# A change to a kernel

A Trainium2 kernel in Tile for eight cores. Each change is traced through the code before it is run; then its result is given, and at the end why.

## The inputs

From the reference program:

~~~python
kernel_name = 'mk_conv_preact_d2_conv_nchw256_49dd4a'
~~~

The reference program's inputs, by name, type and shape, before any split over the cores:

~~~text
x: bfloat16 [8, 256, 56, 56]
L0_conv_weight: bfloat16 [256, 2304]
L1_conv_qkv_w: bfloat16 [768, 256]
L1_conv_proj_w: bfloat16 [256, 512]
L1_conv_bn_gamma: bfloat16 [256]
L1_conv_bn_beta: bfloat16 [256]
L1_conv_bn_mean: bfloat16 [256]
L1_conv_bn_var: bfloat16 [256]
~~~

## The kernel

This version passes the check below.

~~~python
import numpy as np
import ml_dtypes
from concourse import mybir, bass
from concourse.libnrt import PhysicalAddress, logical_to_physical_core_id
import concourse.replica_groups as rg
BF = mybir.dt.bfloat16
F32 = mybir.dt.float32
A = mybir.AluOpType
AF = mybir.ActivationFunctionType
ET = mybir.EngineType
NCORE = 8
TOK = 3136
H = 56
NW = 196
def input_shard_spec():
    return {"x": (("core_a", "core_b", "hbm"), None, None, None)}
def _consts():
    p = np.arange(128)
    win, i, j = p // 16, (p // 4) % 4, p % 4
    same = win[:, None] == win[None, :]
    near = (abs(i[:, None] - i[None, :]) <= 2) & (abs(j[:, None] - j[None, :]) <= 2)
    ident = np.eye(128)
    pool = (same & near) * 0.04
    h4 = (p % 32) // 8
    hm = (h4[:, None] == (np.arange(32) // 8)[None, :]) * 1.0
    h16 = p // 8
    e = np.zeros((128, 2, 32))
    for gg in range(2):
        e[p, gg, gg * 16 + h16] = 1.0
    sel = np.zeros((128, 2, 2, 2, 128))
    for s in range(2):
        for gg in range(2):
            for hf in range(2):
                sel[32 * (2 * s + hf) + 16 * gg + h16, s, gg, hf, p] = 1.0
    ind = (win[:, None] == np.arange(8)[None, :]) * 1.0
    bf = np.concatenate([ident / 2, ident / 2, ident / 2, -ident / 2, ident, pool, hm, e.reshape(128, -1), sel.reshape(128, -1), ind, -ident], 1)
    gmat = (p[:, None] // 8 == p[None, :] // 8) / 8.0
    part = np.concatenate([gmat * (3 / 7), gmat / TOK], 1)
    eps = np.tile(np.array([1e-5, 1e-15]), (128, 1))
    f32 = np.concatenate([gmat, eps, part], 1)
    return bf.astype(ml_dtypes.bfloat16), f32.astype(np.float32)
def kernel(tc, ins, outs):
    nc = tc.nc
    V, S, G, T = nc.vector, nc.scalar, nc.gpsimd, nc.tensor
    PSUM = bass.MemoryType.PSUM
    cb_np, cf_np = _consts()
    cb_d = nc.inline_tensor(cb_np, name="cb")
    cf_d = nc.inline_tensor(cf_np, name="cf")
    out_v = outs[0].rearrange("b (t p) h w -> p b t (h w)", p=128)
    vfix = float(0.04 / np.float32(ml_dtypes.bfloat16(0.04)))
    CH = 256
    chunks = [(2784, 128, 2816, 2912)] + [(t, CH, t, t + CH) for t in range(0, 2816, CH)] + [(2880, CH, 2912, 3136)]
    nch = len(chunks)
    groups = [(0, 8), (8, 16), (16, 24), (24, 32), (32, 39), (39, 44), (44, 51), (51, 56)]
    send_at = [max(k for k, c in enumerate(chunks) if c[2] < 224 * -(-b // 4) and c[3] > 224 * (a // 4)) for a, b in groups]
    with tc.tile_pool(name="const", bufs=1) as cp:
        rcv = [cp.tile([128, 7, 2, (b - a) * 56], BF, name=f"rcv{k}") for k, (a, b) in enumerate(groups)]
        osb = [cp.tile([128, 2, (b - a) * 56], BF, name=f"osb{k}") for k, (a, b) in enumerate(groups)]
        shared = [t[:] for t in rcv]
        S.add_instruction(mybir.InstLoadActFuncSet(act_func_set_id=6, name=nc.get_next_instruction_name(), engine=ET.Activation, ins=[], outs=[]))
        cb = cp.tile([128, cb_np.shape[1]], BF, name="cbt")
        cf = cp.tile([128, cf_np.shape[1]], F32, name="cft")
        half2, halfpm = cb[:, 0:256], cb[:, 256:512]
        ident, IP = cb[:, 512:640], cb[:, 512:768]
        Pm = cb[:, 640:768]
        hm = cb[:, 768:800]
        Em = cb[:, 800:864].rearrange("p (g m) -> p g m", g=2)
        Sel = cb[:, 864:1888].rearrange("p (s g h m) -> p s g h m", s=2, g=2, h=2)
        ind = cb[:, 1888:1896]
        nident = cb[:, 1896:2024]
        gmat, gpart, gsum = cf[:, 0:128], cf[:, 130:258], cf[:, 258:386]
        eps_gn, eps_den = cf[:, 128:129], cf[:, 129:130]
        qkvT = cp.tile([128, 2, 768], BF, name="qkvT")
        projT = cp.tile([128, 4, 256], BF, name="projT")
        bias = cp.tile([128, 2], F32, name="bias")
        nbias = cp.tile([128, 2], F32, name="nbias")
        x1w = cp.tile([128, 2, TOK], BF, name="x1w")
        vbd = [cp.tile([128, 2, 4, 512], BF, name=f"vbd{i}") for i in range(2)]
        qbd_all = cp.tile([128, 2, 4, 4, CH], BF, name="qbd")
        qbd = [qbd_all[:, i] for i in range(2)]
        flat = [t[:].rearrange("p a b c -> p (a b c)") for t in rcv]
        vin = [flat[h].rearrange("p (j r t) -> p j r t", j=4, r=56) for h in range(2)]
        eo = [flat[2 + h][:, 0:3360].rearrange("p (e r t) -> p e r t", e=2, r=56) for h in range(2)]
        with (
            tc.tile_pool(name="p1", bufs=1) as p1,
            tc.tile_pool(name="ptmp", bufs=3) as ptmp,
            tc.tile_pool(name="ps", bufs=2, space=PSUM) as ps,
            tc.tile_pool(name="pm", bufs=3, space=PSUM) as pmp,
            tc.manual_schedule(engines={ET.PE, ET.Activation, ET.DVE, ET.Pool}),
        ):
            xs = p1.tile([128, 2, TOK], BF, name="xs")
            wsb = qbd_all[:].rearrange("p i c g t -> p (i c g t)")[:, 0:4608].rearrange("p (t f) -> p t f", t=2)
            qsb = p1.tile([128, 6, 256], BF, name="qsb")
            pw = p1.tile([128, 2, 512], BF, name="pw")
            bn = p1.tile([128, 4, 2], BF, name="bn")
            convT = p1.tile([128, 2, 12, 256], BF, name="convT")
            xv = ins["x"][0].rearrange("(t p) h w -> p t (h w)", p=128)
            wv = ins["L0_conv_weight"].rearrange("(t p) f -> p t f", p=128)
            HX = 1792
            nc.sync.dma_start(out=xs[:, 0, 0:HX], in_=xv[:, 0, 0:HX])
            nc.sync.dma_start(out=xs[:, 1, 0:HX], in_=xv[:, 1, 0:HX])
            nc.sync.dma_start(out=cb[:, 0:640], in_=cb_d[:, 0:640])
            nc.sync.dma_start(out=xs[:, 0, HX:], in_=xv[:, 0, HX:])
            nc.sync.dma_start(out=xs[:, 1, HX:], in_=xv[:, 1, HX:])
            nc.sync.dma_start(out=wsb[:, 0, 0:1152], in_=wv[:, 0, 0:1152])
            nc.sync.dma_start(out=cf[:], in_=cf_d[:, :])
            nc.sync.dma_start(out=wsb[:, 0, 1152:], in_=wv[:, 0, 1152:])
            nc.sync.dma_start(out=wsb[:, 1], in_=wv[:, 1])
            for q, nm in enumerate(["gamma", "beta", "mean", "var"]):
                nc.sync.dma_start(out=bn[:, q, :], in_=ins[f"L1_conv_bn_{nm}"].rearrange("(t p) -> p t", p=128))
            nc.sync.dma_start(out=cb[:, 640:], in_=cb_d[:, 640:])
            qv = ins["L1_conv_qkv_w"].rearrange("(g h t d) c -> t g h d c", g=2, h=16, t=3)
            for t in range(3):
                for g in range(2):
                    nc.sync.dma_start(out=qsb[:, t * 2 + g, :], in_=qv[t, g])
            nc.sync.dma_start(out=pw[:], in_=ins["L1_conv_proj_w"].rearrange("(t p) f -> p t f", p=128))
            for h in range(2):
                G.memset(eo[h][:, 0, :, 0:1], 0.0)
                G.memset(eo[h][:, 1, :, 28:29], 0.0)
            def group_sums(*terms, early=False):
                pg = pmp.tile([128, 2, 512], F32, name="pge", tag="m")[:, 0] if early else ps.tile([128, 512], F32, name="pg", tag="s")
                for n, (w, me) in enumerate(terms):
                    T.matmul(pg[:, 0:2], lhsT=w, rhs=me, start=n == 0, stop=n == len(terms) - 1)
                return pg
            def rstd(pg, nm):
                gm = cp.tile([128, 2], F32, name=f"gm{nm}")
                V.tensor_copy(gm[:], pg[:, 0:2])
                nv = cp.tile([128, 1], F32, name=f"nv{nm}")
                V.scalar_tensor_tensor(nv[:], gm[:, 0:1], gm[:, 0:1], gm[:, 1:2], op0=A.mult, op1=A.subtract)
                lv = cp.tile([128, 1], F32, name=f"lv{nm}")
                S.activation(lv[:], nv[:], AF.Ln, bias=eps_gn, scale=-1.0)
                rn = cp.tile([128, 2], F32, name=f"rn{nm}")
                S.activation(rn[:, 0:1], lv[:], AF.Exp, scale=-0.5)
                return gm, rn
            def finish(gm, rn):
                V.scalar_tensor_tensor(rn[:, 1:2], gm[:, 0:1], -1.0, rn[:, 0:1], op0=A.mult, op1=A.mult)
                return rn
            def aggregate(stats, nm):
                mv = cp.tile([128, 2], F32, name=f"mv{nm}")
                V.bn_aggr(mv[:], stats)
                V.scalar_tensor_tensor(mv[:, 1:2], mv[:, 0:1], mv[:, 0:1], mv[:, 1:2], op0=A.mult, op1=A.add)
                return mv
            wtap = wsb.rearrange("p o (c y x) -> p o y x c", y=3, x=3)
            def conv_weights(kh, y, oh):
                pt = ps.tile([128, 512], F32, name="pt", tag="s")
                g = [wtap[:, oh, y, x, kh * 128:(kh + 1) * 128] for x in range(3)]
                T.matmul(pt[:, 384:512], lhsT=g[2], rhs=ident, start=True, stop=True)
                T.matmul(pt[:, 0:128], lhsT=g[0], rhs=ident, start=True, stop=True)
                T.matmul(pt[:, 128:384], lhsT=g[0], rhs=half2, start=True, stop=False)
                T.matmul(pt[:, 128:384], lhsT=g[1], rhs=halfpm, start=False, stop=False)
                T.matmul(pt[:, 128:384], lhsT=g[2], rhs=half2, start=False, stop=True)
                S.activation(
                    convT[:, kh, 4 * y:4 * y + 4, oh * 128:(oh + 1) * 128],
                    pt[:].rearrange("p (j o) -> p j o", j=4), AF.Copy,
                )
            def normalise(h, r0, r1, engs, parts=(0, 1)):
                src = xs[:, h, r0 * 56:r1 * 56].rearrange("p (r t e) -> p e r t", t=28, e=2)
                for e in parts:
                    dst = eo[h][:, e, r0:r1, 1 - e:29 - e]
                    if engs[e] is V:
                        V.tensor_scalar(dst, src[:, 1 - e], rn1[h][:, 0:1], rn1[h][:, 1:2], op0=A.mult, op1=A.add)
                    else:
                        S.activation(dst, src[:, 1 - e], AF.Identity, bias=rn1[h][:, 1:2], scale=rn1[h][:, 0:1])
            def transform(h, r0, r1, j, eng):
                ev, od = eo[h][:, 0, r0:r1], eo[h][:, 1, r0:r1]
                a, b, op = (
                    (ev[:, :, 0:28], ev[:, :, 1:29], A.subtract),
                    (od[:, :, 0:28], ev[:, :, 1:29], A.add),
                    (ev[:, :, 1:29], od[:, :, 0:28], A.subtract),
                    (od[:, :, 0:28], od[:, :, 1:29], A.subtract),
                )[j]
                eng.tensor_tensor(vin[h][:, j, r0:r1], a, b, op=op)
            def prepare(r0, r1):
                for h in range(2):
                    normalise(h, r0, r1, (S, S))
                    for j in range(4):
                        transform(h, r0, r1, j, V if j < 2 else G)
            st1 = p1.tile([128, 2, 7, 6], F32, name="st1")
            sq = p1.tile([128, 2, 2], F32, name="sq")
            scr = flat[4][:, 0:HX]
            def act_stats(n, a, b):
                S.activation(scr[:, 0:b - a], xs[:, 1, a:b], AF.Copy, accum_out=sq[:, n, 0:1])
                S.activation(scr[:, 0:b - a], xs[:, 1, a:b], AF.Square, accum_out=sq[:, n, 1:2])
            def warm(n):
                pw_ = pmp.tile([128, 2, 512], F32, name="pwarm", tag="m")
                for _ in range(n):
                    T.matmul(pw_[:, 0, 0:448], lhsT=xs[:, 0, 0:128], rhs=xs[:, 0, 0:448], start=True, stop=True)
            warm(12)
            act_stats(0, 0, 1344)
            act_stats(1, 2688, TOK)
            for k in range(4):
                V.bn_stats(st1[:, 0, k], xs[:, 0, k * 448:(k + 1) * 448])
            V.bn_stats(st1[:, 1, 3], xs[:, 1, 1344:HX])
            for k in range(4, 7):
                V.bn_stats(st1[:, 0, k], xs[:, 0, k * 448:(k + 1) * 448])
            me0 = aggregate(st1[:, 0], "a0")
            G.tensor_tensor(sq[:, 0], sq[:, 0], sq[:, 1], op=A.add)
            conv_weights(0, 1, 0)
            pg0 = group_sums((gmat, me0[:]), early=True)
            conv_weights(0, 0, 0)
            V.bn_stats(st1[:, 1, 4], xs[:, 1, HX:HX + 448])
            V.bn_stats(st1[:, 1, 5], xs[:, 1, HX + 448:2688])
            g0 = rstd(pg0, "a0")
            me1 = aggregate(st1[:, 1, 3:6], "a1")
            conv_weights(0, 2, 0)
            pg1 = group_sums((gsum, sq[:, 0]), (gpart, me1[:]), early=True)
            rn1 = [finish(*g0)]
            conv_weights(1, 1, 0)
            g1 = rstd(pg1, "a1")
            normalise(0, 0, 9, (V, V))
            rn1.append(finish(*g1))
            conv_weights(1, 0, 0)
            normalise(1, 0, 9, (V, S))
            conv_weights(1, 2, 0)
            for j in (0, 3, 1, 2):
                for h in range(2):
                    transform(h, 0, 9, j, G if j == 2 else V)
            bnf = p1.tile([128, 4, 2], F32, name="bnf")
            V.tensor_copy(bnf[:], bn[:])
            lb = p1.tile([128, 2], F32, name="lb")
            S.activation(lb[:], bnf[:, 3, :], AF.Ln, bias=eps_gn)
            inv = p1.tile([128, 2], F32, name="inv")
            S.activation(inv[:], lb[:], AF.Exp, scale=-0.5)
            V.tensor_tensor(inv[:], inv[:], bnf[:, 0, :], op=A.mult)
            mi = p1.tile([128, 2], F32, name="mi")
            V.tensor_tensor(mi[:], bnf[:, 2, :], inv[:], op=A.mult)
            V.tensor_tensor(bias[:], bnf[:, 1, :], mi[:], op=A.subtract)
            pws = p1.tile([128, 2, 4, 4, 32], BF, name="pws")
            def later_weights(k):
                if k == 1:
                    for t in range(2):
                        V.tensor_scalar(
                            pws[:, t].rearrange("p c g m -> p g c m"),
                            pw[:, t].rearrange("p (g c m) -> p g c m", g=4, c=4),
                            inv[:, t:t + 1], None, op0=A.mult,
                        )
                if k == 7:
                    pt = ps.tile([128, 4, 2, 128], BF, name="ptp", tag="s")
                    for c in range(4):
                        for oh in range(2):
                            T.transpose(pt[:, c, oh], pws[:, oh, c].rearrange("p g m -> p (g m)"), ident)
                    S.activation(projT[:].rearrange("p c o -> p (c o)"), pt[:].rearrange("p c t o -> p (c t o)"), AF.Copy)
                if k in (8, 9):
                    kh = k - 8
                    pt = ps.tile([128, 6, 128], BF, name="ptq", tag="s")
                    for q in range(6):
                        T.transpose(pt[:, q], qsb[:, q, kh * 128:(kh + 1) * 128], ident)
                    S.activation(qkvT[:, kh], pt[:].rearrange("p q o -> p (q o)"), AF.Copy)
            def second_stats(t):
                mv = cp.tile([128, 2], F32, name=f"mvb{t}")
                V.bn_aggr(mv[:], st2[:, t])
                me = cp.tile([128, 2], F32, name=f"meb{t}")
                V.tensor_tensor(me[:, 0:1], mv[:, 0:1], bias[:, t:t + 1], op=A.subtract)
                V.scalar_tensor_tensor(me[:, 1:2], me[:, 0:1], me[:, 0:1], mv[:, 1:2], op0=A.mult, op1=A.add)
                return me
            def finish_biased(gm, rn, t):
                V.tensor_tensor(nbias[:, t:t + 1], bias[:, t:t + 1], gm[:, 0:1], op=A.add)
                V.scalar_tensor_tensor(rn[:, 1:2], nbias[:, t:t + 1], -1.0, rn[:, 0:1], op0=A.mult, op1=A.mult)
                return rn
            st2 = p1.tile([128, 2, 7, 6], F32, name="st2")
            for k in range(7):
                if 0 < k < 6:
                    prepare(8 * k + 9, min(8 * k + 17, 56))
                if k < 4:
                    G.memset(([v[:] for v in vbd] + qbd)[k], 0.0)
                for oh in range(2):
                    pm = pmp.tile([128, 2, 512], F32, name="pm", tag="m")
                    m = [pm[:, j // 2, (j % 2) * 224:(j % 2) * 224 + 224] for j in range(4)]
                    seq = [(kh, y) for kh in range(2) for y in (1, 0, 2)]
                    order = [(j, kh, y) for j in (0, 3, 1, 2) for kh, y in seq]
                    for j, kh, y in order:
                        r0 = 1 if (k == 0 and y == 0) else 0
                        r1 = 7 if (k == 6 and y == 2) else 8
                        first, last = (kh, y) == (0, 1), (kh, y) == (1, 2)
                        T.matmul(
                            m[j].rearrange("p (r t) -> p r t", t=28)[:, r0:r1],
                            lhsT=convT[:, kh, y * 4 + j, oh * 128:(oh + 1) * 128],
                            rhs=vin[kh][:, j, 8 * k + r0 + y - 1:8 * k + r1 + y - 1],
                            start=first, stop=last and j in (1, 2),
                        )
                        if last and k == 0 and oh == 0 and j != 2:
                            for kh in range(2):
                                conv_weights(kh, (0, 3, 1).index(j), 1)
                        if last and j in (0, 3):
                            e = 0 if j == 0 else 1
                            T.matmul(
                                m[j].rearrange("p (r t) -> p r t", t=28),
                                lhsT=ident if j == 0 else nident,
                                rhs=xs[:, oh, k * 448:(k + 1) * 448].rearrange("p (r t e) -> p e r t", t=28, e=2)[:, e],
                                start=False, stop=True,
                            )
                    c1 = ptmp.tile([128, 224], F32, name="c1")
                    S.activation(c1[:], m[1], AF.Identity, bias=bias[:, oh:oh + 1])
                    sd = ptmp.tile([128, 2, 224], F32, name="sd")
                    V.tensor_tensor(sd[:, 0], c1[:], m[2], op=A.add)
                    V.tensor_tensor(sd[:, 1], c1[:], m[2], op=A.subtract)
                    dst = x1w[:, oh, k * 448:(k + 1) * 448].rearrange("p (s w i j e) -> p s e i w j", s=2, w=14, i=4, e=2)
                    for e in range(2):
                        for q in range(2):
                            V.tensor_tensor(
                                dst[:, q, e],
                                sd[:, e, q * 112:(q + 1) * 112].rearrange("p (i w j) -> p i w j", i=4, j=2),
                                m[3 * e][:, q * 112:(q + 1) * 112].rearrange("p (i w j) -> p i w j", i=4, j=2),
                                op=A.subtract if e else A.add,
                            )
                    V.bn_stats(st2[:, oh, k], x1w[:, oh, k * 448:(k + 1) * 448])
                    if k == 0 and oh == 0:
                        prepare(9, 17)
                    if k == 6 and oh == 0:
                        mes = [second_stats(0)]
                later_weights(k)
            later_weights(8)
            later_weights(9)
            pgs = [group_sums((gmat, mes[0][:]))]
            warm(7)
            mes.append(second_stats(1))
            g0 = rstd(pgs[0], "b0")
            pgs.append(group_sums((gmat, mes[1][:])))
            warm(4)
            rn2 = [finish_biased(*g0, 0)]
            g1 = rstd(pgs[1], "b1")
            rn2.append(finish_biased(*g1, 1))
            later_weights(7)
            warm(4)
        with (
            tc.tile_pool(name="p2", bufs=2) as p2,
            tc.tile_pool(name="pbig", bufs=3, space=PSUM) as pb,
            tc.tile_pool(name="psml", bufs=2, space=PSUM) as ps,
            tc.collective(replica_groups=[list(range(NCORE))], shared_outs=shared, sems=len(groups)) as cc,
            tc.manual_schedule(engines={ET.PE, ET.Activation, ET.DVE, ET.Pool, ET.SP}),
        ):
            def big(nm):
                return pb.tile([128, 1024], F32, name=nm, tag="b")
            def small(nm):
                return ps.tile([128, 512], F32, name=nm, tag="s")
            st = [dict() for _ in chunks]
            def warm(n):
                pw_ = big("pwarm")
                for _ in range(n):
                    T.matmul(pw_[:, 0:448], lhsT=x1w[:, 0, 0:128], rhs=x1w[:, 0, 0:448], start=True, stop=True)
            def blocks(i):
                return [(b, min(128, chunks[i][1] - 128 * b)) for b in range((chunks[i][1] + 127) // 128)]
            def norm(i):
                t0, n = chunks[i][:2]
                xn = st[i]["xn"] = p2.tile([128, 2, CH], BF, name="xn")
                for t in range(2):
                    V.tensor_scalar(xn[:, t, 0:n], x1w[:, t, t0:t0 + n], rn2[t][:, 0:1], rn2[t][:, 1:2], op0=A.mult, op1=A.add)
            def qkv(i, b):
                if b >= len(blocks(i)):
                    return
                m = blocks(i)[b][1]
                xn = st[i]["xn"]
                if b == 0:
                    st[i]["raw"] = p2.tile([128, 2, 1024], BF, name="raw")
                pq = big("pqkv")
                for kh in range(2):
                    w = xn[:, kh, b * 128:b * 128 + m]
                    T.matmul(pq[0:m, 0:512], lhsT=w, rhs=qkvT[:, kh, 0:512], start=kh == 0, stop=kh == 1)
                    T.matmul(pq[0:m, 512:768], lhsT=w, rhs=qkvT[:, kh, 512:768], start=kh == 0, stop=kh == 1)
                S.activation(st[i]["raw"][0:m, b, 0:768], pq[0:m, 0:768], AF.Copy)
            def relu_k(i):
                m0, nb = blocks(i)[0][1], len(blocks(i))
                kr = st[i]["kr"] = p2.tile([128, 2, 512], BF, name="kr", bufs=3)
                V.tensor_scalar(kr[0:m0, 0:nb, 0:256], st[i]["raw"][0:m0, 0:nb, 256:512], 0.0, None, op0=A.max)
            def pooled(i, b):
                if b >= len(blocks(i)):
                    return
                raw, kr = st[i]["raw"], st[i]["kr"]
                m = blocks(i)[b][1]
                pp = small("pp")
                T.matmul(pp[0:m, :], lhsT=Pm[0:m, 0:m], rhs=raw[0:m, b, 256:768], start=True, stop=True)
                S.activation(raw[0:m, b, 768:1024], pp[0:m, 256:512], AF.Copy, scale=vfix)
                S.activation(kr[0:m, b, 256:512], pp[0:m, 0:256], AF.Relu)
                nb = len(blocks(i))
                if b == nb - 1:
                    for p in range(0, m, 16):
                        nc.sync.dma_start(out=vbd[i % 2][p:p + 16, 0:nb, (p // 16) % 4, :], in_=raw[p:p + 16, 0:nb, 512:1024])
            def q_transposed(i, b):
                if b >= len(blocks(i)):
                    return
                m = blocks(i)[b][1]
                if b == 0:
                    st[i]["qT"] = p2.tile([128, 2, 2, CH], BF, name="qT", bufs=3)
                pq = small("pq")[:].rearrange("p (g s t) -> p g s t", g=2, s=2)
                ipv = IP.rearrange("p (s t) -> p s t", s=2)[0:m, :, 0:m]
                for gg in range(2):
                    T.matmul(pq[:, gg, :, 0:m], lhsT=st[i]["raw"][0:m, b, gg * 128:(gg + 1) * 128], rhs=ipv, start=True, stop=True)
                S.activation(st[i]["qT"][:, :, :, b * 128:b * 128 + m].rearrange("p s g t -> p g s t"), pq[:, :, :, 0:m], AF.Relu)
            def z_sums(i):
                n = chunks[i][1]
                bl = blocks(i)
                nw, nb = bl[0][1] // 16, len(bl)
                pz = small("pz")[:, 0:64].rearrange("p (b g w) -> p b g w", b=2, g=4)
                st[i]["zs"] = zs = p2.tile([128, 4, 2, 8], F32, name="zs")
                for b, m in bl:
                    for g in range(4):
                        T.matmul(pz[:, b, g, 0:nw], lhsT=st[i]["kr"][0:m, b, g * 128:(g + 1) * 128], rhs=ind[0:m, 0:nw], start=True, stop=True)
                S.activation(zs[:, :, 0:nb, 0:nw], pz[:, 0:nb, :, 0:nw].rearrange("p b g w -> p g b w"), AF.Copy)
            def q_z(i, b):
                if b >= len(blocks(i)):
                    return
                zs, m = st[i]["zs"], blocks(i)[b][1]
                if b == 0:
                    st[i]["qz"] = p2.tile([128, 4, CH], BF, name="qz")
                w = slice(b * 128, b * 128 + m)
                G.tensor_tensor(
                    st[i]["qz"][:, :, w].rearrange("p g (w t) -> p g w t", t=16),
                    st[i]["qT"][:, :, :, w].rearrange("p s g (w t) -> p (s g) w t", t=16),
                    zs[:, :, b, 0:m // 16].unsqueeze(3).broadcast_to([128, 4, m // 16, 16]),
                    op=A.mult,
                )
            def denominators(i):
                hn = chunks[i][1] // 2
                pd = small("pd")
                for s in range(2):
                    for hf in range(2):
                        j = 2 * s + hf
                        for gg in range(2):
                            T.matmul(pd[32 * j:32 * j + 32, 0:hn], lhsT=Em[:, gg], rhs=st[i]["qz"][:, 2 * s + gg, hf * hn:(hf + 1) * hn], start=gg == 0, stop=gg == 1, tile_position=(0, 32 * j))
                ld = p2.tile([128, CH // 2], F32, name="ld")
                S.activation(ld[:, 0:hn], pd[:, 0:hn], AF.Ln, bias=eps_den)
                rd = st[i]["rd"] = p2.tile([128, CH // 2], BF, name="rd")
                S.activation(rd[:, 0:hn], ld[:, 0:hn], AF.Exp, scale=-1.0)
            def q_over_den(i):
                n = chunks[i][1]
                hn = n // 2
                pr = big("prd")[:].rearrange("p (s g t) -> p s g t", s=2, g=2)
                for s in range(2):
                    for gg in range(2):
                        for hf in range(2):
                            T.matmul(pr[:, s, gg, hf * hn:(hf + 1) * hn], lhsT=Sel[:, s, gg, hf], rhs=st[i]["rd"][:, 0:hn], start=True, stop=True)
                qn = st[i]["qn"] = p2.tile([128, 4, CH], BF, name="qn")
                V.tensor_tensor(qn[:, :, 0:n], st[i]["qT"][:, :, :, 0:n].rearrange("p s g t -> p (s g) t"), pr[:, :, :, 0:n].rearrange("p s g t -> p (s g) t"), op=A.mult)
            def spread_q(i):
                n, qn = chunks[i][1], st[i]["qn"]
                for c in range(4):
                    eng = nc.sync if i == nch - 2 else nc.scalar if i == nch - 1 and c % 2 else nc.gpsimd
                    eng.dma_start(out=qbd[i % 2][32 * c:32 * c + 32, :, c, 0:n], in_=qn[32 * c:32 * c + 32, :, 0:n])
            def k_t_v(i):
                kv = st[i]["kv"] = p2.tile([128, 2, 32, 32], BF, name="kv", bufs=2)
                for b, m in blocks(i):
                    nr = m // 64
                    pkv = big("pkv")[:].rearrange("p (r c) -> p r c", r=2)
                    for g in range(4):
                        for r in range(nr):
                            for c in range(4):
                                o = g * 128 + c * 32
                                T.matmul(
                                    pkv[32 * c:32 * c + 32, r, g * 128:(g + 1) * 128].rearrange("p (w m) -> p w m", w=4),
                                    lhsT=st[i]["kr"][64 * r:64 * r + 64, b, o:o + 32],
                                    rhs=vbd[i % 2][64 * r:64 * r + 64, b, :, o:o + 32],
                                    start=True, stop=True, tile_position=(64 * r, 32 * c),
                                )
                    V.tensor_tensor(
                        kv[:, b, 0:16 * nr],
                        pkv[:, 0:nr].rearrange("p r (a m) -> p (r a) m", m=32),
                        hm.unsqueeze(1).broadcast_to([128, 16 * nr, 32]),
                        op=A.mult,
                    )
            def q_kv(i):
                n = chunks[i][1]
                pn = big("pn")
                for w in range(n // 16):
                    b, r, w4 = w // 8, (w // 4) % 2, w % 4
                    for g in range(4):
                        T.matmul(
                            pn[32 * g:32 * g + 32, w * 64:(w + 1) * 64].rearrange("p (c t) -> p c t", c=4),
                            lhsT=st[i]["kv"][:, b, r * 16 + g * 4 + w4, :],
                            rhs=qbd[i % 2][:, g, :, w * 16:(w + 1) * 16],
                            start=True, stop=True, tile_position=(0, 32 * g),
                        )
                att = st[i]["att"] = p2.tile([128, 4, CH], BF, name="att")
                S.activation(
                    att[:, :, 0:n].rearrange("p c (w t) -> p c w t", t=16),
                    pn[:, 0:4 * n].rearrange("p (w c t) -> p c w t", c=4, t=16),
                    AF.Copy,
                )
            def project(i):
                c0, n, ta, tb = chunks[i]
                py = small("py")[:].rearrange("p (o t) -> p o t", o=2)
                for oh in range(2):
                    for c in range(4):
                        T.matmul(py[:, oh, 0:n], lhsT=projT[:, c, oh * 128:(oh + 1) * 128], rhs=st[i]["att"][:, c, 0:n], start=c == 0, stop=c == 3)
                for oh in range(2):
                    for sp in range(ta // 224, -(-tb // 224)):
                        t, te = max(ta, 224 * sp), min(tb, 224 * sp + 224)
                        w = slice((t - 224 * sp) // 16, (te - 224 * sp) // 16)
                        for gi, (a, b) in enumerate(groups):
                            i0, i1 = max(a, 4 * sp), min(b, 4 * sp + 4)
                            if i0 >= i1:
                                continue
                            rows = slice(i0 - 4 * sp, i1 - 4 * sp)
                            V.tensor_tensor(
                                osb[gi][:, oh, (i0 - a) * 56:(i1 - a) * 56].rearrange("p (i w j) -> p w i j", w=14, j=4)[:, w],
                                py[:, oh, t - c0:te - c0].rearrange("p (w i j) -> p w i j", i=4, j=4)[:, :, rows],
                                x1w[:, oh, t:te].rearrange("p (w i j) -> p w i j", i=4, j=4)[:, :, rows],
                                op=A.add,
                            )
            def exchange(snd, rec, eng=nc.gpsimd):
                for arm in tc.SwitchCoreId([ET.Pool] if eng is nc.gpsimd else [ET.Pool, ET.SP], n=128):
                    me = arm.logical % 8
                    base = arm.logical - me
                    pa0 = PhysicalAddress.from_phys(logical_to_physical_core_id(base))
                    if me != 0:
                        if snd is not None:
                            mask = rg.get_dma_mask_from_physical(arm.pa.phys, pa0.phys)
                            cc.remote_dma(rcv[snd][:, me - 1], osb[snd][:], remote_sem=cc.sems[snd], pid=pa0.pnc, routing_id=pa0.rid, dma_engine_mask=mask)
                        continue
                    if snd is not None:
                        a, b = groups[snd]
                        nc.gpsimd.dma_start(out=out_v[:, 0, :, a * 56:b * 56], in_=osb[snd][:])
                    if rec is not None:
                        k, r0, r1 = rec
                        if k == 0 and r0 == 0:
                            cc.wait_entry_barrier(synchronizes=[])
                        if r0 == 0:
                            inc = sum(
                                bin(rg.get_dma_mask_from_physical(logical_to_physical_core_id(base + r), pa0.phys)).count("1")
                                for r in range(1, 8)
                            )
                            cc.wait_inc(cc.sems[k], inc, acquire=[rcv[k][:]])
                        a, b = groups[k]
                        eng.dma_start(
                            out=out_v[:, 1 + r0:1 + r1, :, a * 56:b * 56].rearrange("p r t n -> p (r t) n"),
                            in_=rcv[k][:, r0:r1].rearrange("p r t n -> p (r t) n"),
                        )
            todo = []
            def send_after(j):
                if j in send_at:
                    k = send_at.index(j)
                    exchange(k, None)
                    todo.extend([(k, 0, 4), (k, 4, 7)])
            def write_some():
                for rec in todo[:2]:
                    exchange(None, rec)
                del todo[:2]
            norm(0)
            for i in range(nch + 3):
                now, prev, prev2, prev3 = (j if 0 <= j < nch else None for j in (i, i - 1, i - 2, i - 3))
                if now is not None:
                    qkv(now, 0)
                    qkv(now, 1)
                if i == 0:
                    warm(4)
                if i + 1 < nch:
                    norm(i + 1)
                if now is not None:
                    relu_k(now)
                if now is None and prev is not None:
                    g = send_at.index(prev3)
                    warm(6)
                    denominators(prev)
                    project(prev3)
                    exchange(g, None)
                    q_kv(prev2)
                    q_over_den(prev)
                    spread_q(prev)
                    write_some()
                    project(prev2)
                    exchange(g + 1, None)
                    exchange(None, (g, 0, 7), nc.sync)
                    k_t_v(prev)
                    warm(5)
                    q_kv(prev)
                    exchange(None, (g + 1, 0, 7), nc.sync)
                    warm(3)
                    project(prev)
                    exchange(g + 2, None)
                    exchange(None, (g + 2, 0, 7), nc.sync)
                    break
                if prev is not None:
                    denominators(prev)
                if i in (1, 2):
                    warm(3)
                if prev3 is not None:
                    project(prev3)
                    send_after(prev3)
                if now is not None:
                    pooled(now, 0)
                if prev is not None:
                    q_over_den(prev)
                    if now == nch - 1:
                        spread_q(prev)
                if now is not None:
                    pooled(now, 1)
                if prev is not None:
                    k_t_v(prev)
                if now is not None:
                    z_sums(now)
                    q_transposed(now, 0)
                    q_z(now, 0)
                if now is not None:
                    q_transposed(now, 1)
                    q_z(now, 1)
                if prev is not None and now != nch - 1:
                    spread_q(prev)
                if prev2 is not None:
                    q_kv(prev2)
                write_some()
~~~

## The check

Each version is built for the chip and then run in the instruction-level simulator with its race detector on. The run must end, and the outputs must be finite and agree with the reference within bounds. A version can fail by a data race, a semaphore race, a deadlock, NaN or inf, wrong values, a read of memory that it has not written, or a refusal by the build. The simulator fills memory that was never written with NaN and refuses most reads of bytes that still belong to an earlier tile. Tile gives a tile its slot at its first write; tiles of one tag take their slots in the order in which the code first writes them, while other ready work may be reordered; a deadlock over slots is found when the kernel is built. The race detector takes semaphore waits and drains, with what follows from them, as order. Queue order serves between TensorE's matmuls and transposes, except in the row-tile case below; on another engine it does not order a compute instruction's write after an earlier compute instruction's read, whatever the distance. It also counts as data races, when nothing orders them, two engines on one PSUM bank and 32-partition quadrant, reads included; two matmuls from different row tiles of one tiling mode into one bank and quadrant; and two Pool instructions in which different Q7 cores both read or both write the same 16 partitions, the cores being counted from each operand's start partition. A wait on an engine's compute instruction covers its earlier compute instructions. Most reads of SBUF or PSUM bytes last written under another tensor's name are refused, padding included.

## Change 1, to the kernel above

~~~diff
--- before.py
+++ after.py
@@ -141,7 +141,7 @@
                 V.scalar_tensor_tensor(mv[:, 1:2], mv[:, 0:1], mv[:, 0:1], mv[:, 1:2], op0=A.mult, op1=A.add)
                 return mv
             wtap = wsb.rearrange("p o (c y x) -> p o y x c", y=3, x=3)
-            def conv_weights(kh, y, oh):
+            def conv_weights(kh, y, oh, pool=False):
                 pt = ps.tile([128, 512], F32, name="pt", tag="s")
                 g = [wtap[:, oh, y, x, kh * 128:(kh + 1) * 128] for x in range(3)]
                 T.matmul(pt[:, 384:512], lhsT=g[2], rhs=ident, start=True, stop=True)
@@ -149,10 +149,11 @@
                 T.matmul(pt[:, 128:384], lhsT=g[0], rhs=half2, start=True, stop=False)
                 T.matmul(pt[:, 128:384], lhsT=g[1], rhs=halfpm, start=False, stop=False)
                 T.matmul(pt[:, 128:384], lhsT=g[2], rhs=half2, start=False, stop=True)
-                S.activation(
-                    convT[:, kh, 4 * y:4 * y + 4, oh * 128:(oh + 1) * 128],
-                    pt[:].rearrange("p (j o) -> p j o", j=4), AF.Copy,
-                )
+                dst, src = convT[:, kh, 4 * y:4 * y + 4, oh * 128:(oh + 1) * 128], pt[:].rearrange("p (j o) -> p j o", j=4)
+                if pool:
+                    G.tensor_copy(dst, src)
+                else:
+                    S.activation(dst, src, AF.Copy)
             def normalise(h, r0, r1, engs, parts=(0, 1)):
                 src = xs[:, h, r0 * 56:r1 * 56].rearrange("p (r t e) -> p e r t", t=28, e=2)
                 for e in parts:
@@ -197,20 +198,20 @@
             G.tensor_tensor(sq[:, 0], sq[:, 0], sq[:, 1], op=A.add)
             conv_weights(0, 1, 0)
             pg0 = group_sums((gmat, me0[:]), early=True)
-            conv_weights(0, 0, 0)
             V.bn_stats(st1[:, 1, 4], xs[:, 1, HX:HX + 448])
             V.bn_stats(st1[:, 1, 5], xs[:, 1, HX + 448:2688])
             g0 = rstd(pg0, "a0")
+            conv_weights(0, 0, 0, True)
             me1 = aggregate(st1[:, 1, 3:6], "a1")
             conv_weights(0, 2, 0)
             pg1 = group_sums((gsum, sq[:, 0]), (gpart, me1[:]), early=True)
+            g1 = rstd(pg1, "a1")
+            conv_weights(1, 1, 0, True)
             rn1 = [finish(*g0)]
-            conv_weights(1, 1, 0)
-            g1 = rstd(pg1, "a1")
             normalise(0, 0, 9, (V, V))
             rn1.append(finish(*g1))
+            normalise(1, 0, 9, (V, S))
             conv_weights(1, 0, 0)
-            normalise(1, 0, 9, (V, S))
             conv_weights(1, 2, 0)
             for j in (0, 3, 1, 2):
                 for h in range(2):
~~~

### Trace

1. The diff, hunk by hunk.
   - Signature: `conv_weights(kh, y, oh, pool=False)`; no buffer is touched.
   - Evacuation: `S.activation(convT..., pt..., AF.Copy)` becomes a branch. With `pool` true it is `G.tensor_copy(dst, src)`, with `src` a view of `pt` (pool `ps`, tag "s") and `dst` a view of `convT` (SBUF, BF16).
   - Start-up order: `conv_weights(0, 0, 0)` moves below `g0 = rstd(pg0, "a0")` and gets `True`. `g1 = rstd(pg1, "a1")` moves above `conv_weights(1, 1, 0, True)`, which moves above `finish(*g0)`. `normalise(1, 0, 9, (V, S))` moves above `conv_weights(1, 0, 0)`. Tags "s" and "m", `gm`/`rn` tiles, `eo` and `convT` are involved.

2. Which memory does `src` lie in? `pt = ps.tile([128, 512], F32, name="pt", tag="s")`, and the enclosing `with` gives `tc.tile_pool(name="ps", bufs=2, space=PSUM) as ps`. The name `ps` inside `conv_weights` is resolved when the function is called. The second `with` block rebinds `ps` to `psml`, also PSUM, but only after the start-up calls. So `pt` is 512 x 4 = 2048 bytes per partition, one full PSUM bank, and `src` is a rearranged view of that bank.

3. Which engine reads it? `V, S, G, T = nc.vector, nc.scalar, nc.gpsimd, nc.tensor`, so `G.tensor_copy(dst, src)` is issued explicitly to GpSimd and is not an `nc.any` operation that could be routed elsewhere. The Trainium skill's PSUM page says GpSimd can neither read nor write PSUM, and that a GpSimd operation with a PSUM operand fails the compiler back end's verifier.

4. Is the branch reached? The calls with `True` are `conv_weights(0, 0, 0, True)` and `conv_weights(1, 1, 0, True)`. Both are unconditional statements in the traced body of `kernel`, so both instructions are emitted on every build. The calls in the main loop, `conv_weights(kh, (0, 3, 1).index(j), 1)`, leave `pool` at False and still go to ScalarE. Two illegal operands are therefore built, the first right after `rstd(pg0, "a0")`.

5. Could the existing Pool work show that such an operand is tolerated? The printed Pool instructions are `G.memset` on `eo` (views of `rcv`, SBUF), `G.tensor_tensor(sq[:, 0], ...)` with `sq` in `p1` (SBUF), `transform(..., G)` on `eo` and `vin` (SBUF), `G.memset` on `vbd` and `qbd` (SBUF), and in the second part `q_z` with `qz`, `qT` and `zs`, all from `p2` (SBUF). In `z_sums` the PSUM sums `pz` are first copied by `S.activation` into `zs`. None of them names a PSUM tile, so the two new copies are the only Pool accesses to PSUM in the kernel.

6. Shapes of the copy: `dst` is `convT[:, kh, 4y:4y+4, oh*128:(oh+1)*128]`, [128, 4, 128] in BF16; `src` is `p (j o) -> p j o` with j = 4, so [128, 4, 128] in F32. The shapes agree and the cast would be ordinary. The memory space alone is at issue.

7. Does the reordering itself break a tag? Tag "s" has 2 slots. Its first users in order are now `pt(0,1,0)`, `pt(0,0,0)`, `pt(0,2,0)`, `pt(1,1,0)`, `pt(1,0,0)`, `pt(1,2,0)`. The third needs the first one released by its ScalarE copy or the second released by its Pool copy, and the fourth needs two of the first three released by their copies. Each copy is issued directly after its own matmuls, before the next tile of the tag is written. The early group sums use `pmp` tag "m" with 3 slots: `pwarm`, then `pge` twice, each read by the `V.tensor_copy` in its `rstd`. The first `pm` of the loop comes fourth and needs the slot of `pwarm`, which only TensorE writes. No cycle closes here.

8. Does the reordering move a read ahead of its write? `g0 = rstd(pg0, "a0")` still follows `group_sums` for `pg0`. `g1 = rstd(pg1, "a1")` comes directly after `pg1` is formed. `rn1 = [finish(*g0)]` precedes `normalise(0, ...)`, which reads `rn1[0]`; `rn1.append(finish(*g1))` precedes `normalise(1, 0, 9, (V, S))`, which reads `rn1[1]`. The transforms still follow both normalisations. On ScalarE, the `Ln` and `Exp` of `g1` wait for `nv` from VectorE, which waits for `pg1`; TensorE forms `pg1` after `pt(0,2,0)`, whose slot needs only the earlier ScalarE copy of `pt(0,1,0)`. That chain ends.

9. Do the Pool copies close a wait in queue order? The Pool queue holds the `eo` memsets, the `sq` addition (which waits on `act_stats`), then the copy of `pt(0,0,0)` and the copy of `pt(1,1,0)`, and then the `transform(h, 0, 9, 2, G)` pair. The `sq` addition needs only ScalarE work issued before any `conv_weights`. No Pool instruction ahead of a copy depends on that copy, so if the operand were legal the queue would drain.

10. `convT` readers: the loop's matmuls read `convT[:, kh, y * 4 + j, ...]` for `oh == 0`. All six (kh, y) pairs are still produced once each: (0,1), (0,0), (0,2), (1,1), (1,0), (1,2). No slice is left unwritten and none is written twice for `oh` 0. Apart from the engine choice, the data flow would be complete.

11. Weighing. The order changes close at every point tested: slots, reads of `rn1`, the queues, the coverage of `convT`. The engine choice does not close. `pt` lies in PSUM, `G` is GpSimd, and GpSimd has no path to PSUM; the two instructions are emitted on every build, so the fault depends on no schedule or value and comes before any simulated cycle. The forecast is a refusal of the kernel at build, on the `G.tensor_copy(dst, src)` of `conv_weights(0, 0, 0, True)`.

Verdict before the run: the build refuses it (chance of passing: 2 in 100).

### Result

The version was refused by the build.

~~~text
ValueError: I-224 (InstTensorCopy): ins[0], tensor 'pt_218', is in PSUM, which the Pool engine (nc.gpsimd) cannot read or write, and the compiler refuses it. Issue this instruction on nc.vector or nc.scalar, or give it a tensor in SBUF
~~~

## Trying a fix

Steps 2 to 4 found it: tensor 'pt_218', ins[0] of InstTensorCopy I-224, is a `pt` tile of the PSUM pool `ps`, read by `G.tensor_copy(dst, src)`. That one line serves both calls with `True`. VectorE reads PSUM and keeps these copies off ScalarE.

~~~diff
--- before.py
+++ after.py
@@ -152,5 +152,5 @@
                 dst, src = convT[:, kh, 4 * y:4 * y + 4, oh * 128:(oh + 1) * 128], pt[:].rearrange("p (j o) -> p j o", j=4)
                 if pool:
-                    G.tensor_copy(dst, src)
+                    V.tensor_copy(dst, src)
                 else:
                     S.activation(dst, src, AF.Copy)
~~~

VectorE may read the F32 bank and write BF16 `convT` in SBUF. The new risk is its queue: the copy of `pt(0,0,0)` precedes `me1`, but its matmuls need only a free slot and `pg0`, whose `me0` is earlier. The copy of `pt(1,1,0)` follows the VectorE work of `g1`, and its slot can come from the earlier VectorE copy. No cycle closes, `convT` slices stay disjoint, and no other Pool operand is in PSUM, so a pass is likely. Chance of passing: 94 in 100.

The patched version passed the check.

The patched version passed the build and the simulator's check, so the operand's memory space was the fault and no second one showed. It was not run on a chip. The patch cures the fault for the check and keeps the new order and the relief of ScalarE. It gives up the placement on Pool: VectorE now carries both copies. `S.activation` on that line would also be legal, but would put them back on ScalarE.

## Why change 1 failed

The Trainium skill's PSUM page gives the deciding rule: GpSimd can neither read nor write PSUM, while VectorE and ScalarE may read it. Shapes, slots and ordering play no part in the refusal. Before the change the same evacuation was `S.activation(..., AF.Copy)` in every call of `conv_weights`, on an engine that may read the bank.

On a chip. The build refuses this version, so no program exists and nothing reaches a chip.

The trace in hindsight. Steps 2 to 4 decided it and hold.

Step 5 is false where it gives "The printed Pool instructions are" as a full list. It omits, among others, the `nc.gpsimd.dma_start` and the `cc.remote_dma` of `exchange`, the `eng.dma_start` of `exchange` where `eng` keeps its default `nc.gpsimd`, and the `eng.dma_start` that `spread_q` issues on `nc.gpsimd`. Their operands are `osb`, `rcv`, `qn`, `qbd` and the output, none in PSUM, so the conclusion of that step holds.

The build stopped the failing version before its order could be simulated. The patched version keeps that order and passed, which agrees with the slot and `rn1` readings of steps 7 and 8. The Pool queue of step 9 was not tested with the two copies in it, since they now run on VectorE.

To carry over. When a change moves a PSUM evacuation to another engine, check the memory space of each operand against that engine first: `nc.gpsimd` may not take a PSUM tile, while `nc.vector` and `nc.scalar` may read one.
